# A change to a kernel

A Trainium2 kernel in Tile for eight cores. Each change is traced through the code before it is run; then its result is given, and at the end why.

## The inputs

From the reference program:

~~~python
kernel_name = 'mk_macaron_d1_jaxref_r8_9ac9f4'
~~~

The reference program's inputs, by name, type and shape, before any split over the cores:

~~~text
L0_attn_hidden_states: bfloat16 [4, 256, 512]
L0_attn_in_proj_w: bfloat16 [18560, 512]
L0_attn_conv_w: bfloat16 [10240, 1, 4]
L0_attn_conv_b: bfloat16 [10240]
L0_attn_dt_bias: bfloat16 [128]
L0_attn_D: bfloat16 [128]
L0_attn_norm_w: bfloat16 [8192]
L0_attn_out_proj_w: bfloat16 [512, 8192]
L0_ffn_base_W: bfloat16 [512, 512]
L0_ffn_router_W: bfloat16 [8, 512]
L0_ffn_lora_A: bfloat16 [8, 512, 16]
L0_ffn_lora_B: bfloat16 [8, 16, 512]
~~~

## The kernel

This version passes the check below. Parts that the changes do not touch are left out, as marked.

~~~python
import concourse.bass as bass
from concourse import mybir
AF = mybir.ActivationFunctionType
Alu = mybir.AluOpType
BF = mybir.dt.bfloat16
F32 = mybir.dt.float32
I32 = mybir.dt.int32
U32 = mybir.dt.uint32
ALL = ("core_a", "core_b", "hbm")
GROUPS = [list(range(8))]
NSLOT = 6
CONV = {(0, j): "G" for j in (8, 0, 1)}
CONV.update({(0, j): "V" for j in (9, 2, 3, 4, 5)})
CONV.update({(0, j): "P" for j in (6, 7)})
CONV.update({(1, j): "G" for j in (8, 0, 1, 2)})
CONV.update({(1, j): "V" for j in (9, 3, 4, 5, 6)})
CONV.update({(1, j): "P" for j in (7,)})
PE_TILES = sorted({j for (_, j), e in CONV.items() if e == "P"})
PE, ACT, DVE, POOL, SP = range(5)
HOP = 0.2
TABLE = 1.3
class Tmp:
    def __init__(self, tag, make):
        self.tag, self.make, self.ops, self.tile = tag, make, [], None
    def __getitem__(self, k):
        if self.tile is None:
            self.tile = self.make()
        return self.tile[k]
class Op:
    __slots__ = ("eng", "cost", "fn", "deps", "tmps", "lat", "table", "idx", "users", "rank", "unit")
class Plan:
    def __init__(self, bufs):
        self.bufs, self.ops, self.last_w, self.readers = bufs, [], {}, {}
        self.rank, self.unit = 0.0, 0
    def op(self, eng, cost, fn, r=(), w=(), after=(), lat=0.0, table=None):
        o = Op()
        o.rank, o.unit = self.rank, self.unit
        o.eng, o.cost, o.fn, o.lat, o.table, o.idx = eng, cost, fn, lat, table, len(self.ops)
        deps = set(after)
        for k in r:
            if k in self.last_w:
                deps.add(self.last_w[k])
        for k in w:
            if k in self.last_w:
                deps.add(self.last_w[k])
            deps.update(self.readers.get(k, ()))
        for k in r:
            self.readers.setdefault(k, []).append(o)
        for k in w:
            self.last_w[k] = o
            self.readers[k] = []
        deps.discard(o)
        o.deps = deps
        o.tmps = [k for k in dict.fromkeys(tuple(r) + tuple(w)) if isinstance(k, Tmp)]
        for t in o.tmps:
            t.ops.append(o)
        self.ops.append(o)
        return o
    def at(self, rank):
        self.rank = rank
        self.unit += 1
    def link(self):
        for o in self.ops:
            o.users = []
        for o in self.ops:
            for d in o.deps:
                d.users.append(o)
    def schedule(self, shift, slack):
# ... lines 69 to 78 left out
        while ready:
            best = None
            cand = []
            for o in ready:
                t = free[o.eng]
                for d in o.deps:
                    e = end[d.idx] + (HOP if d.eng != o.eng else 0.0)
                    if e > t:
                        t = e
                ok = True
                for m in o.tmps:
                    if m in taken:
# ... lines 91 to 110 left out
            if best is None:
                return None, None
            t, o = min(
                ((t, o) for t, o in cand if t <= best + slack),
# ... lines 115 to 130 left out
        if len(order) < n:
            return None, None
        return max(end), [o for _, _, o in order]
    def issue(self, tries):
        import random
# ... lines 136 to 151 left out
        for o in best[1]:
            for m in o.tmps:
                m[:]
            o.fn()
        return best[0]
def input_shard_spec():
    return {
        "L0_attn_hidden_states": (None, ALL, None),
        "L0_attn_dt_bias": (ALL,),
        "L0_attn_D": (ALL,),
        "L0_attn_norm_w": (ALL,),
        "L0_attn_out_proj_w": (None, ALL),
    }
def kernel(tc, ins, outs):
    from contextlib import ExitStack
    with ExitStack() as es:
        _body(es, tc, ins, outs)
def _body(es, tc, ins, outs):
    nc = tc.nc
    ET = mybir.EngineType
    x_d = ins["L0_attn_hidden_states"]
    w_in = ins["L0_attn_in_proj_w"]
    conv_w = ins["L0_attn_conv_w"]
    conv_b = ins["L0_attn_conv_b"]
    out = outs[0]
    const = es.enter_context(tc.sbuf_pool(name="const", bufs=1))
    work = es.enter_context(tc.sbuf_pool(name="work", bufs=2))
    small = es.enter_context(tc.sbuf_pool(name="small", bufs=4))
    dram = es.enter_context(tc.tile_pool(name="dram", bufs=1, space=bass.MemoryType.DRAM))
# ... lines 181 to 184 left out
    def mm_tile():
        return ps_mm.tile([128, 512], F32, name="mm", tag="mm")
    def tr_tile(shape):
        return ps_mm.tile(shape, BF, name="trp", tag="mm")
    xc = const.tile([128, 10, 1024], BF, name="xc")
    gs = const.tile([128, 8, 4, 2, 128], BF, name="gs")
    E = const.tile([128, NSLOT, 16, 128], BF, name="E")
    scr_n = [0]
    def scratch():
        i = scr_n[0]
        scr_n[0] += 1
        return scr[:, 128 * i : 128 * i + 128]
    wst = E[:, 0:3].rearrange("p c h l -> p (c h l)").rearrange("p (j d) -> p j d", j=12)
    wgt = E[:, 4:6].rearrange("p c h l -> p (c h l)").rearrange("p (j d) -> p j d", j=8)
    gflat = gs[:].rearrange("p j b x t -> p (j b x t)")
    wost = gflat[:, 0:4096].rearrange("p (j c) -> p j c", j=4)
    scr = gflat[:, 4096:8192].bitcast(F32)
    scs_t = const.tile([128, 2, 1024], F32, name="scs")
    scs = [scs_t[:, i, :] for i in range(2)]
    bw = gflat[:, 4096:6144].rearrange("p (j d) -> p j d", j=4)
    xin = const.tile([128, 512], BF, name="xin")
    nc.sync.dma_start(out=xin[:], in_=x_d.rearrange("b a f -> (b a) f"))
    rt_w = const.tile([8, 512], BF, name="rt_w")
    nc.scalar.dma_start(out=rt_w[:], in_=ins["L0_ffn_router_W"][:, :])
    nc.scalar.dma_start(
        out=bw, in_=ins["L0_ffn_base_W"].rearrange("(j p) d -> p j d", p=128)
    )
    nc.scalar.preload_act_table_set("natural_log_exp_and_others")
    pid = nc.sync.partition_id()
    wdt = const.tile([16, 512], BF, name="wdt")
    rl = const.tile([128, 4, 136], BF, name="rl")
    for k in range(4):
        nc.sync.dma_start(
            out=rl[:, k, 8:136].rearrange("p (e r) -> p e r", e=8),
            in_=ins["L0_ffn_lora_A"][:, 128 * k : 128 * k + 128, :].rearrange("e p r -> p e r"),
        )
    nc.sync.dma_start(out=wdt[:], in_=w_in[bass.ds(pid * 16 + 18432, 16), :])
    nc.sync.dma_start(out=wst[:, 8, :], in_=w_in[bass.ds(pid * 128 + 16384, 128), :])
    nc.sync.dma_start(out=wst[:, 9, :], in_=w_in[bass.ds(pid * 128 + 17408, 128), :])
    lb = const.tile([128, 512], BF, name="lb")
    nc.sync.dma_start(out=lb[:], in_=ins["L0_ffn_lora_B"].rearrange("e r d -> (e r) d"))
    for q in range(2):
        nc.sync.dma_start(
            out=wst[:, 4 * q : 4 * q + 4, :],
            in_=w_in[bass.ds(pid * 1024 + 8192 + 512 * q, 512), :].rearrange(
                "(j p) d -> p j d", p=128
            ),
        )
    for q in range(2):
        nc.sync.dma_start(
            out=wgt[:, 4 * q : 4 * q + 4, :],
            in_=w_in[bass.ds(pid * 1024 + 512 * q, 512), :].rearrange("(j p) d -> p j d", p=128),
        )
    dtb = const.tile([1, 8, 16], BF, name="dtb")
    nc.sync.dma_start(
        out=dtb[:], in_=ins["L0_attn_dt_bias"][:].unsqueeze(0).unsqueeze(1).to_broadcast([1, 8, 16])
    )
    cw = const.tile([128, 10, 4], BF, name="cw")
    cb = const.tile([128, 10], BF, name="cb")
    nc.sync.dma_start(
        out=cw[:, 0:8, :],
        in_=conv_w[bass.ds(pid * 1024, 1024), :, :].rearrange("(j p) o k -> p j (o k)", p=128),
    )
    for i in range(2):
        nc.sync.dma_start(
            out=cw[:, 8 + i, :],
            in_=conv_w[bass.ds(pid * 128 + 8192 + 1024 * i, 128), :, :].rearrange("p o k -> p (o k)"),
        )
    nc.sync.dma_start(
        out=cb[:, 0:8],
        in_=conv_b[bass.ds(pid * 1024, 1024)].rearrange("(j p) -> p j", p=128),
        allow_slow_non_contiguous=True,
    )
    for i in range(2):
        nc.sync.dma_start(
            out=cb[:, 8 + i : 9 + i],
            in_=conv_b[bass.ds(pid * 128 + 8192 + 1024 * i, 128)].unsqueeze(1),
        )
    nw = const.tile([128, 8], BF, name="nw")
    nc.sync.dma_start(
        out=nw[:],
        in_=ins["L0_attn_norm_w"].rearrange("(j p) -> p j", p=128),
        allow_slow_non_contiguous=True,
    )
    dcol = const.tile([128, 8], BF, name="dcol")
    dview = ins["L0_attn_D"].rearrange("(j q) -> q j", q=2)
    for q in range(2):
        nc.sync.dma_start(
            out=dcol[64 * q : 64 * q + 64, :],
            in_=dview[q].partition_broadcast(64),
            allow_slow_non_contiguous=True,
        )
    def late_loads():
        nc.vector.memset(wost[:, :, 0:1], 0.0)
        nc.sync.dma_start(
            out=wost, in_=ins["L0_attn_out_proj_w"].rearrange("(j p) c -> p j c", p=128)
        )
    zz = const.tile([128, 512], BF, name="zz")
    nc.vector.memset(zz[:], 0.0)
    def warm(n):
        pw = mm_tile()
        for _ in range(n):
            nc.tensor.matmul(pw[:], lhsT=zz[:, 0:128], rhs=zz[:], start=True, stop=True)
    warm(10)
    identf = const.tile([128, 128], F32, name="identf")
    nc.gpsimd.memset(identf[:], 1.0)
    nc.gpsimd.affine_select(
        out=identf[:], in_=identf[:], pattern=[[-1, 128]], compare_op=Alu.is_equal,
        fill=0.0, base=0, channel_multiplier=1,
    )
    ident = const.tile([128, 128], BF, name="ident")
    nc.gpsimd.tensor_copy(ident[:], identf[:])
    ones = const.tile([128, 1], BF, name="ones")
    nc.gpsimd.memset(ones[:], 1.0)
    mhalf = const.tile([128, 1], F32, name="mhalf")
    nc.gpsimd.memset(mhalf[:], -0.5)
    etile = const.tile([128, 1], F32, name="etile")
    nc.gpsimd.memset(etile[:], 2.718281828459045)
    iot8 = const.tile([128, 8], F32, name="iot8")
    nc.gpsimd.iota(
        iot8[:], pattern=[[1, 8]], base=0, channel_multiplier=0,
        allow_small_or_imprecise_dtypes=True,
    )
    ip = const.tile([128, 8], I32, name="ip")
    nc.gpsimd.iota(ip[:], pattern=[[0, 8]], base=0, channel_multiplier=1)
    tri = const.tile([128, 128], BF, name="tri")
    nc.gpsimd.memset(tri[:], 1.0)
    nc.gpsimd.affine_select(
        out=tri[:], in_=tri[:], pattern=[[1, 128]], compare_op=Alu.is_ge,
        fill=0.0, base=0, channel_multiplier=-1,
    )
    def pool_pow(dst, src):
        nc.gpsimd.tensor_tensor(dst, src, mhalf[:], op=Alu.pow)
    a8 = const.tile([128, 8], F32, name="a8")
    acol = const.tile([128, 1], F32, name="acol")
    ip2 = small.tile([128, 8], I32, name="ip2")
    nc.vector.tensor_single_scalar(ip2[:], ip[:], 15, op=Alu.bitwise_and)
    ipf = const.tile([128, 8], F32, name="ipf")
    nc.vector.tensor_copy(ipf[:], ip2[:])
    nc.vector.scalar_tensor_tensor(
        out=a8[:], in0=iot8[:], scalar=-16.0, in1=ipf[:], op0=Alu.mult, op1=Alu.subtract
    )
    nc.vector.tensor_scalar(a8[:], a8[:], -1.0, None, op0=Alu.add)
    nc.sync.dma_start(out=acol[:], in_=a8[:, bass.ds(pid, 1)])
    iota240 = scr[:, 14 * 128 : 14 * 128 + 240]
    nc.gpsimd.iota(
        iota240, pattern=[[1, 240]], base=-112, channel_multiplier=0,
        allow_small_or_imprecise_dtypes=True,
    )
    sel = const.tile([128, 240], BF, name="sel")
    def layernorm(dst, src):
        st = small.tile([128, 6], F32, name="st")
        nc.vector.bn_stats(st[:], src)
        mv = small.tile([128, 2], F32, name="mv")
        nc.vector.bn_aggr(mv[:], st[:])
        ve = small.tile([128, 1], F32, name="ve")
        nc.vector.tensor_scalar(ve[:], mv[:, 1:2], 1e-5, None, op0=Alu.add)
        rs = small.tile([128, 1], F32, name="rs")
        pool_pow(rs[:], ve[:])
        nc.vector.tensor_scalar(dst, src, mv[:, 0:1], rs[:], op0=Alu.subtract, op1=Alu.mult)
    def tr4(src):
        pt = tr_tile([128, 4, 128])
        for k in range(4):
            nc.tensor.transpose(pt[:, k, :], src[:, 128 * k : 128 * k + 128], ident[:])
        return pt
    wT = const.tile([128, 4, 18, 128], BF, name="wT")
    woT = const.tile([128, 8, 512], BF, name="woT")
    def w_unit(j, eng=None):
        pt = tr4(wst[:, j, :] if j < 10 else wgt[:, j - 10, :])
        (eng or nc.scalar.copy)(wT[:, :, j, :], pt[:])
    def wo_unit(j):
        pt = tr_tile([128, 4, 128])
        for o in range(4):
            nc.tensor.transpose(pt[:, o, :], wost[:, o, 128 * j : 128 * j + 128], ident[:])
        nc.vector.tensor_scalar(
            woT[:, j, :].rearrange("p (o q) -> p o q", o=4), pt[:], nw[:, j : j + 1], None,
            op0=Alu.mult,
        )
    def nothing():
        pass
    def ffn1(acc, src, fill):
        h = work.tile([128, 512], BF, name="h")
        layernorm(h[:], src)
        fill[0]()
        pt = tr4(h)
        hT = work.tile([128, 4, 128], BF, name="hT")
        nc.vector.tensor_copy(hT[:], pt[:])
        fill[4]()
        prl = mm_tile()
        for k in range(4):
            nc.tensor.matmul(
                prl[:, 0:136], lhsT=hT[:, k, :], rhs=rl[:, k, :], start=k == 0, stop=k == 3
            )
        fill[5]()
        nc.tensor.matmul(
            acc[:], lhsT=ident[:], rhs=xin[:], start=True, stop=False, skip_group_check=True
        )
        for k in range(4):
            nc.tensor.matmul(
                acc[:], lhsT=hT[:, k, :], rhs=bwT[:, k, :], start=False, stop=False,
                skip_group_check=True,
            )
        mx = small.tile([128, 8], F32, name="mx")
        ix = small.tile([128, 8], U32, name="ix")
        nc.vector.max(mx[:], prl[:, 0:8])
        d21 = small.tile([128, 1], F32, name="d21")
        nc.vector.tensor_sub(d21[:], mx[:, 1:2], mx[:, 0:1])
        ed = small.tile([128, 1], F32, name="ed")
        nc.gpsimd.tensor_tensor(ed[:], etile[:], d21[:], op=Alu.pow)
        nc.vector.max_index(ix[:], mx[:], prl[:, 0:8])
        ixf = small.tile([128, 2], F32, name="ixf")
        nc.vector.tensor_copy(ixf[:], ix[:, 0:2])
        fill[2]()
        o0 = small.tile([128, 8], F32, name="o0")
        nc.vector.tensor_scalar(o0[:], iot8[:], ixf[:, 0:1], None, op0=Alu.is_equal)
        den = small.tile([128, 1], F32, name="den")
        nc.vector.tensor_scalar(den[:], ed[:], 1.0, None, op0=Alu.add)
        o1 = small.tile([128, 8], F32, name="o1")
        nc.vector.tensor_scalar(
            o1[:], iot8[:], ixf[:, 1:2], ed[:], op0=Alu.is_equal, op1=Alu.mult
        )
        rec = small.tile([128, 1], F32, name="rec")
        nc.vector.reciprocal(rec[:], den[:])
        nc.vector.tensor_add(o0[:], o0[:], o1[:])
        nc.vector.tensor_scalar(o0[:], o0[:], rec[:], None, op0=Alu.mult)
        mid = work.tile([128, 8, 16], BF, name="mid")
        nc.vector.tensor_tensor(
            out=mid[:],
            in0=prl[:, 8:136].rearrange("p (e r) -> p e r", e=8),
            in1=o0[:].unsqueeze(2).to_broadcast([128, 8, 16]),
            op=Alu.mult,
        )
        pm = tr_tile([128, 128])
        nc.tensor.transpose(pm[:], mid[:].rearrange("p e r -> p (e r)"), ident[:])
        midT = work.tile([128, 128], BF, name="midT")
        nc.vector.tensor_copy(midT[:], pm[:])
        nc.tensor.matmul(
            acc[:], lhsT=midT[:], rhs=lb[:], start=False, stop=True, skip_group_check=True
        )
        fill[3]()
    bwT = const.tile([128, 4, 512], BF, name="bwT")
    zt = const.tile([128, 4, 240], BF, name="zt")
    nc.gpsimd.memset(zt[:], 0.0)
    def prep_ffn():
        prt = tr_tile([128, 4, 8])
        for k in range(4):
            nc.tensor.transpose(prt[:, k, :], rt_w[:, 128 * k : 128 * k + 128], ident[0:8, 0:8])
        nc.scalar.copy(rl[:, :, 0:8], prt[:])
    def prep_bw(lo, hi):
        for j in range(lo, hi):
            pt = tr4(bw[:, j, :])
            dst = bwT[:, :, 128 * j : 128 * j + 128]
            if j == 1:
                nc.vector.tensor_scalar(dst, pt[:], 0.5, None, op0=Alu.mult)
            else:
                nc.scalar.mul(dst, pt[:], 0.5)
    def prep_dt():
        pz = tr_tile([128, 4, 16])
        for k in range(4):
            nc.tensor.transpose(pz[:, k, :], wdt[:, 128 * k : 128 * k + 128], ident[0:16, 0:16])
        nc.scalar.copy(zt[:, :, 112:128], pz[:])
    def fill3():
        prep_dt()
        for j in (8, 9, 0, 1, 2):
            w_unit(j)
    acc1 = ps_acc.tile([128, 512], F32, name="acc")
    ffn1(
        acc1, xin[:],
        (prep_ffn, nothing, nothing, fill3, lambda: prep_bw(0, 2), lambda: prep_bw(2, 4)),
    )
    h1 = work.tile([128, 512], BF, name="h1", tag="h")
    layernorm(h1[:], acc1[:])
    hown = const.tile([128, 512], BF, name="hown")
    pt = tr4(h1)
    nc.vector.tensor_copy(hown[:].rearrange("p (k t) -> p k t", k=4), pt[:])
    x1a = const.tile([128, 512], BF, name="x1a")
    x1b = const.tile([128, 512], BF, name="x1b")
    nc.vector.tensor_copy(x1a[:], acc1[:])
    nc.vector.tensor_sub(x1b[:], acc1[:], x1a[:])
    hall = const.tile([128, 8, 512], BF, name="hall")
    with tc.collective(replica_groups=GROUPS, shared_outs=[hall[:]], sems=1) as cc:
        (recv,) = cc.sems
        inc = cc.remote_dma_broadcast_einops(
            hall[:], hown[:], remote_sem=recv, repeat="R p f -> S p R f"
        )
        cc.wait_inc(recv, inc, acquire=[hall[:]])
    hv = hall[:].rearrange("p R (k b a) -> p k b R a", k=4, b=4)
    hx = hall[:].rearrange("p R (k q a) -> p k q R a", k=4, q=8)
    for j in (3, 4, 5, 6, 7) + tuple(range(10, 18)):
        w_unit(j)
    nc.vector.tensor_scalar(sel[:], iota240, ipf[:, 0:1], None, op0=Alu.is_equal)
    cbf = const.tile([128, 10], F32, name="cbf")
    nc.vector.tensor_copy(cbf[:], cb[:])
    cwf = const.tile([128, 10, 4], F32, name="cwf")
    nc.vector.tensor_copy(cwf[:], cw[:])
    sl = const.tile([128, 8, 128], BF, name="sl")
    sr = const.tile([128, 8, 512], BF, name="sr")
    nc.gpsimd.memset(sl[:], 1.0)
    pi = small.tile([128, 8], I32, name="pi")
    nc.vector.tensor_single_scalar(pi[:], ip[:], 31, op=Alu.bitwise_and)
    pf = small.tile([128, 4], F32, name="pf")
    nc.vector.tensor_copy(pf[:], pi[:, 0:4])
    nc.vector.scalar_tensor_tensor(
        out=pf[:], in0=iot8[:, 0:4], scalar=-3.0, in1=pf[:], op0=Alu.mult, op1=Alu.add
    )
    p1 = small.tile([128, 4], F32, name="p1")
    nc.vector.tensor_scalar(p1[:], pf[:], 3.0, None, op0=Alu.is_ge)
    p2 = small.tile([128, 4], F32, name="p2")
    nc.vector.tensor_scalar(p2[:], pf[:], 6.0, None, op0=Alu.is_lt)
    nc.vector.tensor_mul(p1[:], p1[:], p2[:])
    nc.vector.tensor_copy(
        sr[:, 0, :].rearrange("p (h l) -> p h l", h=4),
        p1[:].unsqueeze(2).to_broadcast([128, 4, 128]),
    )
    for c in range(1, 8):
        nc.vector.tensor_copy(sr[:, c, :], sr[:, 0, :])
    dg = const.tile([128, len(PE_TILES), 4, 128], BF, name="dg")
    for j in PE_TILES:
        for k in range(4):
            nc.vector.tensor_scalar(
                dg[:, PE_TILES.index(j), k, :], ident[:], cw[:, j, k : k + 1], None, op0=Alu.mult
            )
    dD = const.tile([128, 8, 128], BF, name="dD")
    for j in range(8):
        nc.vector.tensor_scalar(dD[:, j, :], ident[:], dcol[:, j : j + 1], None, op0=Alu.mult)
    onesr = const.tile([1, 128], BF, name="onesr")
    nc.gpsimd.memset(onesr[:], 1.0)
    onesf = scratch()
    nc.gpsimd.memset(onesf, 1.0)
    p = const.tile([128, 10, 4, 260], BF, name="p")
    nc.gpsimd.memset(p[:, :, :, 0:4], 0.0)
    two = lambda ap: ap.rearrange("p (b t) -> p b t", b=2)
    perm = lambda ap: ap.rearrange("p (S x a) -> p x S a", S=4, x=2)
    plan = Plan(
        {
            "mm": 3, "big": 2, "acc": 1, "cvt": 1, "xT": 2, "G": 2, "BT": 2,
            "xs": 2, "prev": 2, "yg": 2, "sq": 2, "snd": 2, "small": 4, "h": 2, "hT": 2, "mid": 2,
            "midT": 2,
        }
    )
    op = plan.op
    def mm(shape=(128, 512), dt=F32):
        return Tmp("mm", lambda: ps_mm.tile(list(shape), dt, name="mm", tag="mm"))
    def big(shape):
        return Tmp("big", lambda: ps_big.tile(list(shape), F32, name="big", tag="big"))
    def wk(tag, shape, dt=BF):
        return Tmp(tag, lambda: work.tile(list(shape), dt, name=tag, tag=tag))
    def sm(shape, dt=F32, tag="sm"):
        return small.tile(list(shape), dt, name=tag)
    xdt, axd, exd, lxd, dt, ldt, dA, ecs, dw = (scratch() for _ in range(9))
    cs = const.tile([128, 128], F32, name="cs")
    v = const.tile([128, 128], F32, name="v")
    pdt = mm()
    def f():
        for c in range(8):
            b, hf = c // 2, c % 2
            for k in range(4):
                nc.tensor.matmul(
                    pdt[:, 0:128],
                    lhsT=zt[:, k, 112 - 16 * c : 240 - 16 * c],
                    rhs=hv[:, k, b, 4 * hf : 4 * hf + 4, :],
                    start=(c == 0 and k == 0),
                    stop=False,
                )
        nc.tensor.matmul(
            pdt[:, 0:128], lhsT=dtb[:].rearrange("p c h -> p (c h)"), rhs=onesr[:],
            start=False, stop=True,
        )
    dt_mm = op(PE, 2.2, f, w=[pdt])
    op(DVE, 0.2, lambda: nc.vector.tensor_copy(xdt, pdt[:, 0:128]), r=[pdt], w=["xdt"])
    op(DVE, 0.2, lambda: nc.vector.scalar_tensor_tensor(
        out=axd, in0=xdt, scalar=-1.0, in1=xdt, op0=Alu.mult, op1=Alu.min), r=["xdt"], w=["axd"])
    op(SP, 0.5, late_loads, r=["xdt"], w=["wost"], lat=6.0)
    op(ACT, 0.2, lambda: nc.scalar.activation(exd, axd, AF.Exp), r=["axd"], w=["exd"], table="e")
    op(ACT, 0.2, lambda: nc.scalar.activation(lxd, exd, AF.Ln, bias=1.0), r=["exd"], w=["lxd"],
       table="e")
    def f():
        nc.vector.scalar_tensor_tensor(
            out=dt, in0=xdt, scalar=0.0, in1=lxd, op0=Alu.max, op1=Alu.add
        )
        nc.vector.tensor_scalar(dt, dt, 0.001, 100.0, op0=Alu.max, op1=Alu.min)
    op(DVE, 0.5, f, r=["xdt", "lxd"], w=["dt"])
    op(ACT, 0.2, lambda: nc.scalar.activation(ldt, dt, AF.Ln), r=["dt"], w=["ldt"], table="e")
    def f():
        nc.vector.tensor_scalar(dA, dt, acol[:], None, op0=Alu.mult)
        nc.vector.tensor_tensor_scan(
            out=cs[:], data0=onesf, data1=dA, initial=0.0, op0=Alu.mult, op1=Alu.add
        )
    op(DVE, 0.7, f, r=["dt"], w=["cs"])
    op(DVE, 0.2, lambda: nc.vector.tensor_sub(v[:], ldt, cs[:]), r=["ldt", "cs"], w=["v"])
    spl = const.tile([128, 2, 3, 128], BF, name="spl")
    d_cs = dram.tile([3, 128, 128], BF, name="d_cs")
    d_v = dram.tile([4, 4, 3, 8, 128], BF, name="d_v")
    def split3(src, i):
        rem = src
        for t in range(3):
            nc.vector.tensor_copy(spl[:, i, t, :], rem)
            if t < 2:
                r = scratch()
                nc.vector.tensor_sub(r, rem, spl[:, i, t, :])
                rem = r
    op(DVE, 1.4, lambda: split3(cs[:], 0), r=["cs"], w=["spl0"])
    op(DVE, 1.4, lambda: split3(v[:], 1), r=["v"], w=["spl1"])
    def f():
        nc.sync.dma_start(out=d_cs[:].rearrange("t p l -> p t l"), in_=spl[:, 0])
    op(SP, 0.5, f, r=["spl0"], w=["dcs"], lat=2.0)
    def f():
        for t in range(3):
            nc.sync.dma_start(
                out=d_v[:, :, t].rearrange("g h c l -> c (g h) l"), in_=spl[:, 1, t, :]
            )
    op(SP, 1.3, f, r=["spl1"], w=["dv"], lat=2.0)
    def f():
        for t in range(3):
            nc.sync.dma_start(
                out=sr[:].rearrange("(g r) c f -> g r c f", r=32)[:, t],
                in_=d_cs[t].rearrange("(c g h) l -> g c (h l)", c=8, g=4),
            )
    op(SP, 1.3, f, r=["dcs"], w=["sr"], lat=2.0)
    def f():
        for g in range(4):
            nc.sync.dma_start(
                out=sl[32 * g + 3 : 32 * g + 15, :, :],
                in_=d_v[g].rearrange("h t c l -> (h t) c l"),
            )
# ... lines 610 to 613 left out
    ecsT = const.tile([128, 128], F32, name="ecsT")
    dwT = const.tile([128, 128], BF, name="dwT")
    pe1 = mm()
    def f():
        nc.tensor.transpose(pe1[:, 0:128], ecs, identf[:])
        nc.tensor.transpose(pe1[:, 128:256], dw, identf[:])
    op(PE, 0.5, f, r=["ecs", "dw"], w=[pe1])
    scr_ops = list(plan.ops)
    def f():
        nc.vector.tensor_copy(ecsT[:], pe1[:, 0:128])
        nc.vector.tensor_copy(dwT[:], pe1[:, 128:256])
# ... lines 625 to 628 left out
        def f():
            for k in range(4):
                for hf in range(2):
                    nc.tensor.matmul(
                        pp[:, hf, :], lhsT=wT[:, k, j, :], rhs=hv[:, k, 2 * hf : 2 * hf + 2],
                        start=k == 0, stop=k == 3,
                    )
# ... lines 636 to 640 left out
    def wo_plan(j):
        pt = mm((128, 4, 128), BF)
        def f():
            for o in range(4):
                nc.tensor.transpose(pt[:, o, :], wost[:, o, 128 * j : 128 * j + 128], ident[:])
        wost_ops.append(op(PE, 0.3, f, r=["wost"], w=[pt]))
        op(DVE, 0.39, lambda: nc.vector.tensor_scalar(
            woT[:, j, :].rearrange("p (o q) -> p o q", o=4), pt[:], nw[:, j : j + 1], None,
            op0=Alu.mult), r=[pt], w=["woT%d" % j])
    exp_ops, seg_ops = [], []
    def seg(c, q):
        pg = big([128, 2, 512])
        buf = scs[(2 * c + q) % 2]
        def f():
            for g in range(2):
                hg = 2 * q + g
                nc.tensor.matmul(
                    pg[:, g, :],
                    lhsT=sl[32 * hg : 32 * hg + 15, c, :],
                    rhs=sr[32 * hg : 32 * hg + 15, c, :],
                    start=True, stop=True, tile_position=(32 * hg, 0),
                )
        seg_ops.append(op(PE, 0.65, f, r=["sl", "sr"], w=[pg]))
# ... lines 664 to 669 left out
))
    def conv(hf, j):
        win = lambda k: p[:, j, 2 * hf : 2 * hf + 2, 1 + k : 257 + k]
        dst = xc[:, j, 512 * hf : 512 * hf + 512]
        wc = lambda k: cwf[:, j, k : k + 1]
        how = CONV[hf, j]
        key, raw, src = "xc%d_%d" % (hf, j), "raw%d_%d" % (hf, j), "p%d" % j
        if how == "P":
            pc = mm()
            def f():
                for k in range(4):
                    nc.tensor.matmul(
                        pc[:], lhsT=dg[:, PE_TILES.index(j), k, :], rhs=win(k),
                        start=k == 0, stop=k == 3,
                    )
            op(PE, 1.05, f, r=[src], w=[pc])
            op(ACT, 0.57, lambda: nc.scalar.activation(
                dst, pc[:], AF.Silu, bias=cbf[:, j : j + 1]), r=[pc], w=[key], table="s")
            return
        if how == "V":
            t = Tmp("cvt", lambda: work.tile([128, 4, 512], BF, name="cvt", bufs=1))
            def f():
                nc.vector.tensor_scalar(
                    two(t[:, 3]), win(3), wc(3), cbf[:, j : j + 1], op0=Alu.mult, op1=Alu.add
                )
                for k in range(3):
                    nc.vector.tensor_scalar(two(t[:, k]), win(k), wc(k), None, op0=Alu.mult)
            op(DVE, 1.1, f, r=[src], w=[t])
            def f():
                nc.vector.tensor_tensor(t[:, 0:2], t[:, 0:2], t[:, 2:4], op=Alu.add)
# ... lines 700 to 702 left out
        else:
            def f():
                t = work.tile([128, 512], F32, name="cgt", bufs=1)
                nc.gpsimd.tensor_scalar(
                    two(t[:]), win(3), wc(3), cbf[:, j : j + 1], op0=Alu.mult, op1=Alu.add
                )
                for k in range(3):
                    q = work.tile([128, 512], F32, name="cgq", bufs=1)
                    nc.gpsimd.tensor_scalar(
                        two(q[:]), win(k), wc(k), 0.0, op0=Alu.mult, op1=Alu.add
                    )
                    nc.gpsimd.tensor_tensor(t[:] if k < 2 else dst, t[:], q[:], op=Alu.add)
            op(POOL, 6.95, f, r=[src], w=[raw])
        op(ACT, 0.52, lambda: nc.scalar.activation(dst, dst, AF.Silu), r=[raw], w=[key],
           table="s")
    def gate(hf, j):
        pp = mm()
        def f():
            for k in range(4):
                nc.tensor.matmul(
                    pp[:], lhsT=wT[:, k, 10 + j, :], rhs=hx[:, k, 4 * hf : 4 * hf + 4],
                    start=k == 0, stop=k == 3,
                )
        op(PE, 1.05, f, after=[dt_mm], w=[pp])
# ... lines 727 to 730 left out
    rcv = const.tile([128, 8, 512], BF, name="rcv")
    xTs, prevs, ygs, yos = {}, {}, {}, {}
    xkeys = lambda hf, js=range(10): ["xc%d_%d" % (hf, j) for j in js]
    def prep(c):
# ... lines 735 to 740 left out
        op(PE, 0.15, lambda: nc.tensor.matmul(
            pcb[:, 0:128], lhsT=xc[:, 8, tok], rhs=xc[:, 9, tok], start=True, stop=True),
            r=xkeys(hb, (8, 9)) + [G], w=[pcb])
        op(DVE, 0.2, lambda: nc.vector.tensor_tensor(
            out=G[:], in0=pcb[:, 0:128], in1=tri[:], op=Alu.mult), r=[pcb], w=[G])
        M = E[:, c % NSLOT]
        op(DVE, 1.14, lambda: nc.vector.tensor_tensor(
            out=M, in0=M, in1=G[:].unsqueeze(1).to_broadcast([128, 16, 128]), op=Alu.mult),
            r=[G], w=["E%d_0" % (c % NSLOT), "E%d_1" % (c % NSLOT)])
        def f():
            for j in range(8):
                nc.tensor.transpose(px[:, j, :], xc[:, j, tok], ident[:])
        op(PE, 0.55, f, r=xkeys(hb, range(8)) + [xT], w=[px, "px"])
        op(ACT, 0.9, lambda: nc.scalar.copy(xT[:], px[:].rearrange("p j t -> p (j t)")),
           r=[px], w=[xT])
        if hf == 0:
            pb, BT, xs = mm((128, 128), BF), wk("BT", [128, 128]), wk("xs", [128, 16, 64])
            op(PE, 0.07, lambda: nc.tensor.transpose(pb[:], xc[:, 8, tok], ident[:]),
               r=xkeys(hb, (8,)) + [BT], w=[pb])
            op(DVE, 0.13, lambda: nc.vector.tensor_copy(BT[:], pb[:]), r=[pb], w=[BT])
            op(DVE, 1.14, lambda: nc.vector.tensor_tensor(
                out=xs[:],
                in0=xT[:].rearrange("p (h q) -> p h q", h=16),
                in1=dwT[:, 16 * c : 16 * c + 16].unsqueeze(2).to_broadcast([128, 16, 64]),
                op=Alu.mult), r=[xT, "dwT"], w=[xs, "xs"])
            pst, prev = big([128, 1024]), wk("prev", [128, 1024])
            prevs[b] = prev
            def f():
                xsf = xs[:].rearrange("p h q -> p (h q)")
                for q in range(2):
                    nc.tensor.matmul(
                        pst[:, 512 * q : 512 * q + 512], lhsT=BT[:],
                        rhs=xsf[:, 512 * q : 512 * q + 512], start=True, stop=True,
                    )
            op(PE, 0.55, f, r=[BT, xs, prev], w=[pst])
            op(ACT, 0.9, lambda: nc.scalar.copy(prev[:], pst[:]), r=[pst], w=[prev])
    def main(c):
# ... lines 778 to 781 left out
        if hf == 1:
            pyo, yo, prev = big([128, 1024]), wk("xs", [128, 16, 64]), prevs[b]
            def f():
                for q in range(2):
                    nc.tensor.matmul(
                        pyo[:, 512 * q : 512 * q + 512], lhsT=xc[:, 9, tok],
                        rhs=prev[:, 512 * q : 512 * q + 512], start=True, stop=True,
                    )
            op(PE, 0.55, f, r=[prev, yo] + xkeys(hb, (9,)), w=[pyo, "xs"])
            yop = op(DVE, 1.14, lambda: nc.vector.tensor_tensor(
                out=yo[:],
                in0=pyo[:].rearrange("p (h q) -> p h q", h=16),
                in1=ecsT[:, 16 * c : 16 * c + 16].unsqueeze(2).to_broadcast([128, 16, 64]),
                op=Alu.mult), r=[pyo, "ecsT"], w=[yo])
        else:
            ygs[b] = wk("yg", [128, 8, 2, 128])
        py, yg = big([128, 8, 128]), ygs[b]
        def f():
            for j in range(8):
                nc.tensor.matmul(
                    py[:, j, :], lhsT=dD[:, j, :], rhs=perm(xc[:, j, tok]),
                    start=j % 4 == 0, stop=False, skip_group_check=True,
                )
            if hf == 1:
                yof = yo[:].rearrange("p h q -> p (h q)")
                for j in range(8):
                    nc.tensor.matmul(
                        py[:, j, :], lhsT=yof[:, 128 * j : 128 * j + 128], rhs=perm(ident[:]),
                        start=False, stop=False, skip_group_check=True,
                    )
            for j in range(8):
                for q in range(2):
                    nc.tensor.matmul(
                        py[64 * q : 64 * q + 64, j, :],
                        lhsT=xT[:, 128 * j + 64 * q : 128 * j + 64 * q + 64],
                        rhs=perm(M[:, 2 * j + q, :]),
                        start=False, stop=True, skip_group_check=True,
                        tile_position=(0, 64 * q),
                    )
# ... lines 821 to 823 left out
        for xx in range(2) if c == 7 else (None,):
            xs_ = slice(0, 2) if xx is None else slice(xx, xx + 1)
            op(DVE, 1.14 if xx is None else 0.6, lambda xs_=xs_: nc.vector.tensor_tensor(
                out=yg[:, :, xs_, s],
                in0=py[:].rearrange("p j (x t) -> p j x t", x=2)[:, :, xs_, :],
                in1=gs[:, :, b, xs_, s],
                op=Alu.mult), r=[py, yg] + ["gs%d_%d" % (hb, j) for j in range(8)],
                w=["yg%d_%d_%d" % (b, hf, x) for x in ((0, 1) if xx is None else (xx,))])
    def outproj(b, xx):
# ... lines 833 to 838 left out
        def f():
            for j in range(8):
                nc.tensor.matmul(
                    po[:], lhsT=yg[:, j, xx, :], rhs=woT[:, j, :], start=j == 0, stop=j == 7
                )
            for j in range(8):
                nc.tensor.matmul(
                    pss[:, 0:1], lhsT=sq[:, j, :], rhs=ones[:], start=j == 0, stop=j == 7
                )
        op(PE, 2.3, f, r=yk + [sq, snd] + ["woT%d" % j for j in range(8)], w=[po, pss, "po"])
        st = {}
        def f():
            st["ms"] = sm([128, 1], tag="ms")
            nc.vector.tensor_scalar(
                st["ms"][:], pss[:, 0:1], 1.0 / 1024, 1e-5, op0=Alu.mult, op1=Alu.add
            )
        op(DVE, 0.07, f, r=[pss], w=["ms%d" % u])
        def f():
            st["rs"] = sm([128, 1], tag="rso")
            pool_pow(st["rs"][:], st["ms"][:])
        op(POOL, 0.55, f, r=["ms%d" % u], w=["rs%d" % u])
        op(ACT, 0.57, lambda: nc.scalar.mul(snd[:], po[:], st["rs"][:]), r=[po, "rs%d" % u], w=[snd])
        def f():
            dst = rcv[:, u, :]
            with tc.collective(replica_groups=GROUPS, shared_outs=[dst], sems=1) as cc:
                (rv,) = cc.sems
                n = cc.remote_dma_broadcast_einops(
                    dst, snd[:], remote_sem=rv, rearrange="R (S a) f -> S (R a) f"
                )
                cc.wait_inc(rv, n, acquire=[dst])
# ... lines 869 to 871 left out
    def ffn2(half):
        acc = Tmp("acc", lambda: ps_acc.tile([128, 512], F32, name="acc"))
        def f():
            for i, t in enumerate((x1a, x1b)):
                nc.tensor.matmul(
                    acc[:], lhsT=ident[:], rhs=t[:], start=i == 0, stop=False,
                    skip_group_check=True,
                )
        op(PE, 0.55, f, w=[acc])
        for u in range(6, 8) if half else range(6):
            if u == 7:
                warms = Tmp("mm", lambda: ps_mm.tile([128, 512], F32, name="mm", tag="mm"))
                def f():
                    for _ in range(6):
                        nc.tensor.matmul(
                            warms[:], lhsT=zz[:, 0:128], rhs=zz[:], start=True, stop=True
                        )
                op(PE, 1.6, f, r=["rcv6"], w=[warms, acc])
            op(PE, 0.27, lambda u=u: nc.tensor.matmul(
                acc[:], lhsT=sel[:, 112 - 16 * u : 240 - 16 * u], rhs=rcv[:, u, :],
                start=False, stop=False, skip_group_check=True), r=["rcv%d" % u], w=[acc])
        h, hT = wk("h", [128, 512]), wk("hT", [128, 4, 128])
        op(DVE, 2.7, lambda: layernorm(h[:], acc[:]), r=[acc], w=[h])
        pt = mm((128, 4, 128), BF)
        def f():
            for k in range(4):
                nc.tensor.transpose(pt[:, k, :], h[:, 128 * k : 128 * k + 128], ident[:])
        op(PE, 0.3, f, r=[h, hT], w=[pt])
        op(DVE, 0.33, lambda: nc.vector.tensor_copy(hT[:], pt[:]), r=[pt], w=[hT])
        prl, st = mm(), {}
        def f():
            for k in range(4):
                nc.tensor.matmul(
                    prl[:, 0:136], lhsT=hT[:, k, :], rhs=rl[:, k, :], start=k == 0, stop=k == 3
                )
        op(PE, 0.4, f, r=[hT], w=[prl])
        def f():
            for k in range(4):
                nc.tensor.matmul(
                    acc[:], lhsT=hT[:, k, :], rhs=bwT[:, k, :], start=False, stop=False,
                    skip_group_check=True,
                )
        op(PE, 1.05, f, r=[hT], w=[acc])
        n = "f%d" % half
        def f():
            st["mx"], st["ix"] = sm([128, 8], tag="mx"), sm([128, 8], U32, tag="ix")
            st["d21"], st["ixf"] = sm([128, 1], tag="d21"), sm([128, 2], tag="ixf")
            nc.vector.max(st["mx"][:], prl[:, 0:8])
            nc.vector.tensor_sub(st["d21"][:], st["mx"][:, 1:2], st["mx"][:, 0:1])
        op(DVE, 0.3, f, r=[prl], w=[n + "d"])
        def f():
            st["ed"] = sm([128, 1], tag="ed")
            nc.gpsimd.tensor_tensor(st["ed"][:], etile[:], st["d21"][:], op=Alu.pow)
        op(POOL, 0.55, f, r=[n + "d"], w=[n + "e"])
        def f():
            nc.vector.max_index(st["ix"][:], st["mx"][:], prl[:, 0:8])
            nc.vector.tensor_copy(st["ixf"][:], st["ix"][:, 0:2])
            st["o0"] = sm([128, 8], tag="o0")
            nc.vector.tensor_scalar(
                st["o0"][:], iot8[:], st["ixf"][:, 0:1], None, op0=Alu.is_equal
            )
        op(DVE, 0.5, f, r=[prl, n + "d"], w=[n + "o"])
        mid, midT = wk("mid", [128, 8, 16]), wk("midT", [128, 128])
        def f():
            ed, o0 = st["ed"], st["o0"]
            den, o1, rec = sm([128, 1], tag="den"), sm([128, 8], tag="o1"), sm([128, 1], tag="rec")
            nc.vector.tensor_scalar(den[:], ed[:], 1.0, None, op0=Alu.add)
            nc.vector.tensor_scalar(
                o1[:], iot8[:], st["ixf"][:, 1:2], ed[:], op0=Alu.is_equal, op1=Alu.mult
            )
            nc.vector.reciprocal(rec[:], den[:])
            nc.vector.tensor_add(o0[:], o0[:], o1[:])
            nc.vector.tensor_scalar(o0[:], o0[:], rec[:], None, op0=Alu.mult)
            nc.vector.tensor_tensor(
                out=mid[:],
                in0=prl[:, 8:136].rearrange("p (e r) -> p e r", e=8),
                in1=o0[:].unsqueeze(2).to_broadcast([128, 8, 16]),
                op=Alu.mult,
            )
        op(DVE, 1.0, f, r=[prl, n + "e", n + "o"], w=[mid])
        pm = mm((128, 128), BF)
        op(PE, 0.07, lambda: nc.tensor.transpose(
            pm[:], mid[:].rearrange("p e r -> p (e r)"), ident[:]), r=[mid, midT], w=[pm])
        op(DVE, 0.13, lambda: nc.vector.tensor_copy(midT[:], pm[:]), r=[pm], w=[midT])
        op(PE, 0.27, lambda: nc.tensor.matmul(
            acc[:], lhsT=midT[:], rhs=lb[:], start=False, stop=True, skip_group_check=True),
            r=[midT], w=[acc])
        rows = slice(96, 128) if half else slice(0, 96)
        op(DVE, 0.6, lambda: nc.vector.tensor_copy(x3[rows, :], acc[rows, :]),
           r=[acc], w=["x3%d" % half])
        def f():
            with tc.collective(replica_groups=GROUPS, shared_outs=[fin[rows]], sems=1) as cc:
                (rv,) = cc.sems
                n = cc.remote_dma_broadcast_einops(
                    fin[rows], x3[rows, :], remote_sem=rv, repeat="R p f -> S p R f"
                )
                cc.wait_inc(rv, n, acquire=[fin[rows]])
        op(POOL, 3.0, f, r=["x3%d" % half], w=["fin%d" % half],
           after=[o for o in plan.ops if o.eng == PE and o in gate_ops])
        def f():
            for b in (3,) if half else range(3):
                eng = nc.sync
                eng.dma_start(
                    out=out[b].rearrange("(R a) f -> a R f", R=8), in_=fin[32 * b : 32 * b + 32]
                )
        op(SP, 0.8, f, r=["fin%d" % half], w=["out%d" % half], lat=3.0)
    at = plan.at
# ... lines 979 to 984 left out
    def segs(c, r):
        for q in range(2):
            at(r + 1.3 * q)
            seg(c, q)
# ... lines 989 to 1018 left out
~~~

## The check

Each version is built for the chip and then run in the instruction-level simulator with its race detector on. The run must end, and the outputs must be finite and agree with the reference within bounds. A version can fail by a data race, a semaphore race, a deadlock, NaN or inf, wrong values, a read of memory that it has not written, or a refusal by the build. The simulator fills memory that was never written with NaN and refuses most reads of bytes that still belong to an earlier tile. Tile gives a tile its slot at its first write; tiles of one tag take their slots in the order in which the code first writes them, while other ready work may be reordered; a deadlock over slots is found when the kernel is built. The race detector takes semaphore waits and drains, with what follows from them, as order. Queue order serves between TensorE's matmuls and transposes, except in the row-tile case below; on another engine it does not order a compute instruction's write after an earlier compute instruction's read, whatever the distance. It also counts as data races, when nothing orders them, two engines on one PSUM bank and 32-partition quadrant, reads included; two matmuls from different row tiles of one tiling mode into one bank and quadrant; and two Pool instructions in which different Q7 cores both read or both write the same 16 partitions, the cores being counted from each operand's start partition. A wait on an engine's compute instruction covers its earlier compute instructions. Most reads of SBUF or PSUM bytes last written under another tensor's name are refused, padding included.

## Change 1, to the kernel above

~~~diff
--- before.py
+++ after.py
@@ -209,20 +209,29 @@
     nc.scalar.dma_start(
         out=bw, in_=ins["L0_ffn_base_W"].rearrange("(j p) d -> p j d", p=128)
     )
+    rl = const.tile([128, 4, 136], BF, name="rl")
+    rla = const.tile([128, 8, 64], BF, name="rla")
+    nc.scalar.dma_start(
+        out=rla[:], in_=ins["L0_ffn_lora_A"].rearrange("e (p k) r -> p e (k r)", k=4)
+    )
+    lb = const.tile([128, 512], BF, name="lb")
+    nc.scalar.dma_start(out=lb[:], in_=ins["L0_ffn_lora_B"].rearrange("e r d -> (e r) d"))
+    srow = const.tile([18, 128], BF, name="srow")
+    drow = const.tile([1, 16], BF, name="drow")
+    dtb = const.tile([1, 8, 16], BF, name="dtb")
+    nc.scalar.dma_start(
+        out=dtb[:], in_=ins["L0_attn_dt_bias"][:].unsqueeze(0).unsqueeze(1).to_broadcast([1, 8, 16])
+    )
+    nc.scalar.dma_start(
+        out=srow[10:18, :], in_=ins["L0_attn_norm_w"].rearrange("(j p) -> j p", p=128)
+    )
+    nc.scalar.dma_start(out=drow[:], in_=ins["L0_attn_D"][:].unsqueeze(0))
     nc.scalar.preload_act_table_set("natural_log_exp_and_others")
     pid = nc.sync.partition_id()
     wdt = const.tile([16, 512], BF, name="wdt")
-    rl = const.tile([128, 4, 136], BF, name="rl")
-    for k in range(4):
-        nc.sync.dma_start(
-            out=rl[:, k, 8:136].rearrange("p (e r) -> p e r", e=8),
-            in_=ins["L0_ffn_lora_A"][:, 128 * k : 128 * k + 128, :].rearrange("e p r -> p e r"),
-        )
     nc.sync.dma_start(out=wdt[:], in_=w_in[bass.ds(pid * 16 + 18432, 16), :])
     nc.sync.dma_start(out=wst[:, 8, :], in_=w_in[bass.ds(pid * 128 + 16384, 128), :])
     nc.sync.dma_start(out=wst[:, 9, :], in_=w_in[bass.ds(pid * 128 + 17408, 128), :])
-    lb = const.tile([128, 512], BF, name="lb")
-    nc.sync.dma_start(out=lb[:], in_=ins["L0_ffn_lora_B"].rearrange("e r d -> (e r) d"))
     for q in range(2):
         nc.sync.dma_start(
             out=wst[:, 4 * q : 4 * q + 4, :],
@@ -235,44 +244,24 @@
             out=wgt[:, 4 * q : 4 * q + 4, :],
             in_=w_in[bass.ds(pid * 1024 + 512 * q, 512), :].rearrange("(j p) d -> p j d", p=128),
         )
-    dtb = const.tile([1, 8, 16], BF, name="dtb")
+    wrow = const.tile([10, 512], BF, name="wrow")
     nc.sync.dma_start(
-        out=dtb[:], in_=ins["L0_attn_dt_bias"][:].unsqueeze(0).unsqueeze(1).to_broadcast([1, 8, 16])
-    )
-    cw = const.tile([128, 10, 4], BF, name="cw")
-    cb = const.tile([128, 10], BF, name="cb")
+        out=wrow[0:8, :],
+        in_=conv_w[bass.ds(pid * 1024, 1024), :, :].rearrange("(j p) o k -> j (p o k)", p=128),
+    )
     nc.sync.dma_start(
-        out=cw[:, 0:8, :],
-        in_=conv_w[bass.ds(pid * 1024, 1024), :, :].rearrange("(j p) o k -> p j (o k)", p=128),
+        out=srow[0:8, :], in_=conv_b[bass.ds(pid * 1024, 1024)].rearrange("(j p) -> j p", p=128)
     )
     for i in range(2):
         nc.sync.dma_start(
-            out=cw[:, 8 + i, :],
-            in_=conv_w[bass.ds(pid * 128 + 8192 + 1024 * i, 128), :, :].rearrange("p o k -> p (o k)"),
-        )
-    nc.sync.dma_start(
-        out=cb[:, 0:8],
-        in_=conv_b[bass.ds(pid * 1024, 1024)].rearrange("(j p) -> p j", p=128),
-        allow_slow_non_contiguous=True,
-    )
-    for i in range(2):
+            out=wrow[8 + i : 9 + i, :],
+            in_=conv_w[bass.ds(pid * 128 + 8192 + 1024 * i, 128), :, :]
+            .rearrange("p o k -> (p o k)")
+            .unsqueeze(0),
+        )
         nc.sync.dma_start(
-            out=cb[:, 8 + i : 9 + i],
-            in_=conv_b[bass.ds(pid * 128 + 8192 + 1024 * i, 128)].unsqueeze(1),
-        )
-    nw = const.tile([128, 8], BF, name="nw")
-    nc.sync.dma_start(
-        out=nw[:],
-        in_=ins["L0_attn_norm_w"].rearrange("(j p) -> p j", p=128),
-        allow_slow_non_contiguous=True,
-    )
-    dcol = const.tile([128, 8], BF, name="dcol")
-    dview = ins["L0_attn_D"].rearrange("(j q) -> q j", q=2)
-    for q in range(2):
-        nc.sync.dma_start(
-            out=dcol[64 * q : 64 * q + 64, :],
-            in_=dview[q].partition_broadcast(64),
-            allow_slow_non_contiguous=True,
+            out=srow[8 + i : 9 + i, :],
+            in_=conv_b[bass.ds(pid * 128 + 8192 + 1024 * i, 128)].unsqueeze(0),
         )
     def late_loads():
         nc.vector.memset(wost[:, :, 0:1], 0.0)
@@ -294,6 +283,8 @@
     )
     ident = const.tile([128, 128], BF, name="ident")
     nc.gpsimd.tensor_copy(ident[:], identf[:])
+    onesr = const.tile([1, 128], BF, name="onesr")
+    nc.gpsimd.memset(onesr[:], 1.0)
     ones = const.tile([128, 1], BF, name="ones")
     nc.gpsimd.memset(ones[:], 1.0)
     mhalf = const.tile([128, 1], F32, name="mhalf")
@@ -332,6 +323,10 @@
         allow_small_or_imprecise_dtypes=True,
     )
     sel = const.tile([128, 240], BF, name="sel")
+    nc.gpsimd.tensor_copy(
+        rl[:, :, 8:136].rearrange("p k (e r) -> p k e r", e=8),
+        rla[:].rearrange("p e (k r) -> p k e r", k=4),
+    )
     def layernorm(dst, src):
         st = small.tile([128, 6], F32, name="st")
         nc.vector.bn_stats(st[:], src)
@@ -342,6 +337,13 @@
         rs = small.tile([128, 1], F32, name="rs")
         pool_pow(rs[:], ve[:])
         nc.vector.tensor_scalar(dst, src, mv[:, 0:1], rs[:], op0=Alu.subtract, op1=Alu.mult)
+    def tr4s(src):
+        pt = tr_tile([128, 4, 128])
+        for k in range(4):
+            nc.tensor.transpose(
+                pt[:, k, :], src.rearrange("p (q k) -> p k q", k=4)[:, k, :], ident[:]
+            )
+        return pt
     def tr4(src):
         pt = tr_tile([128, 4, 128])
         for k in range(4):
@@ -366,7 +368,7 @@
         h = work.tile([128, 512], BF, name="h")
         layernorm(h[:], src)
         fill[0]()
-        pt = tr4(h)
+        pt = tr4s(h[:])
         hT = work.tile([128, 4, 128], BF, name="hT")
         nc.vector.tensor_copy(hT[:], pt[:])
         fill[4]()
@@ -428,11 +430,13 @@
     def prep_ffn():
         prt = tr_tile([128, 4, 8])
         for k in range(4):
-            nc.tensor.transpose(prt[:, k, :], rt_w[:, 128 * k : 128 * k + 128], ident[0:8, 0:8])
+            nc.tensor.transpose(
+                prt[:, k, :], rt_w[:].rearrange("p (q k) -> p k q", k=4)[:, k, :], ident[0:8, 0:8]
+            )
         nc.scalar.copy(rl[:, :, 0:8], prt[:])
     def prep_bw(lo, hi):
         for j in range(lo, hi):
-            pt = tr4(bw[:, j, :])
+            pt = tr4s(bw[:, j, :])
             dst = bwT[:, :, 128 * j : 128 * j + 128]
             if j == 1:
                 nc.vector.tensor_scalar(dst, pt[:], 0.5, None, op0=Alu.mult)
@@ -473,10 +477,28 @@
     for j in (3, 4, 5, 6, 7) + tuple(range(10, 18)):
         w_unit(j)
     nc.vector.tensor_scalar(sel[:], iota240, ipf[:, 0:1], None, op0=Alu.is_equal)
+    psm = tr_tile([128, 64])
+    for k in range(4):
+        nc.tensor.transpose(
+            psm[:, 10 * k : 10 * k + 10],
+            wrow[:].rearrange("j (p k) -> j k p", k=4)[:, k, :],
+            ident[0:10, 0:10],
+        )
+    nc.tensor.transpose(psm[:, 40:58], srow[:], ident[0:18, 0:18])
+    pdc = mm_tile()
+    nc.tensor.matmul(pdc[:, 0:16], lhsT=onesr[:], rhs=drow[:], start=True, stop=True)
+    cwf = const.tile([128, 10, 4], F32, name="cwf")
+    nc.vector.tensor_copy(cwf[:], psm[:, 0:40].rearrange("p (k j) -> p j k", k=4))
     cbf = const.tile([128, 10], F32, name="cbf")
-    nc.vector.tensor_copy(cbf[:], cb[:])
-    cwf = const.tile([128, 10, 4], F32, name="cwf")
-    nc.vector.tensor_copy(cwf[:], cw[:])
+    nc.vector.tensor_copy(cbf[:], psm[:, 40:50])
+    nw = const.tile([128, 8], F32, name="nw")
+    nc.vector.tensor_copy(nw[:], psm[:, 50:58])
+    dcol = const.tile([128, 8], F32, name="dcol")
+    for q in range(2):
+        nc.vector.tensor_copy(
+            dcol[64 * q : 64 * q + 64, :],
+            pdc[64 * q : 64 * q + 64, 0:16].rearrange("p (j q) -> p q j", q=2)[:, q, :],
+        )
     sl = const.tile([128, 8, 128], BF, name="sl")
     sr = const.tile([128, 8, 512], BF, name="sr")
     nc.gpsimd.memset(sl[:], 1.0)
@@ -502,13 +524,11 @@
     for j in PE_TILES:
         for k in range(4):
             nc.vector.tensor_scalar(
-                dg[:, PE_TILES.index(j), k, :], ident[:], cw[:, j, k : k + 1], None, op0=Alu.mult
+                dg[:, PE_TILES.index(j), k, :], ident[:], cwf[:, j, k : k + 1], None, op0=Alu.mult
             )
     dD = const.tile([128, 8, 128], BF, name="dD")
     for j in range(8):
         nc.vector.tensor_scalar(dD[:, j, :], ident[:], dcol[:, j : j + 1], None, op0=Alu.mult)
-    onesr = const.tile([1, 128], BF, name="onesr")
-    nc.gpsimd.memset(onesr[:], 1.0)
     onesf = scratch()
     nc.gpsimd.memset(onesf, 1.0)
     p = const.tile([128, 10, 4, 260], BF, name="p")
@@ -895,7 +915,9 @@
         pt = mm((128, 4, 128), BF)
         def f():
             for k in range(4):
-                nc.tensor.transpose(pt[:, k, :], h[:, 128 * k : 128 * k + 128], ident[:])
+                nc.tensor.transpose(
+                    pt[:, k, :], h[:].rearrange("p (q k) -> p k q", k=4)[:, k, :], ident[:]
+                )
         op(PE, 0.3, f, r=[h, hT], w=[pt])
         op(DVE, 0.33, lambda: nc.vector.tensor_copy(hT[:], pt[:]), r=[pt], w=[hT])
         prl, st = mm(), {}
~~~

### Trace

1. Hunks in order.
 (a) Scalar-queue loads of `rla`, `lb`, `dtb`, `srow[10:18]`, `drow`; the four `rl` loads and the sync `lb` load go.
 (b) `wrow` and `srow[0:10]` on sync replace `cw`, `cb`, `nw`, `dcol`.
 (c) `onesr` moves up.
 (d) A Pool copy goes from `rla` to `rl[:, :, 8:136]`.
 (e) `tr4s` is added and used in `ffn1`, `prep_bw` and, written out, in `prep_ffn` and `ffn2`.
 (f) `psm` and `pdc` (tag "mm") produce `cwf`, `cbf`, `nw`, `dcol`.
 (g) `dg` takes `cwf`.

2. Is the new feature order consistent? `"e (p k) r -> p e (k r)"` gives `rla[p,e,16k+r] = A[e,4p+k,r]`. The Pool copy puts it at `rl[p,k,8+16e+r]`: first k=0,e=0 from columns 0..15; middle k=2,e=4 from 32..47 to 72..87; last k=3,e=7 from 48..63 to 120..135. `tr4s` gives `hT[q,k,t] = h[t,4q+k]`. Router columns become `rt_w[e,4q+k]`, and `bwT[q,k,128j+o]` takes column 4q+k of `bw`. Every contraction pairs feature 4q+k with itself. `ffn2` has the same transposes. `h1`, `hown` and `w_unit` keep `tr4`, whose order is 128k+p on both sides. The values close.

3. Is the Pool copy legal and ordered? Both operands are SBUF, partition dim first, three free dims (4, 8, 16). All cores keep their own partitions. Columns 0:8 come from `nc.scalar.copy(rl[:, :, 0:8], prt[:])`, disjoint from 8:136, and Tile orders both before the `prl` matmuls. No unwritten column remains.

4. Are the row tiles fully written? `wrow` rows 0..7 come from one DMA, 8 and 9 from i=0 and i=1. `srow` rows 0..7, 8, 9 are on sync and 10..17 on scalar. `drow` has 16 values, the same 16 the old `dview` split. `pid` is used only by sync DMAs. Reads of 10 and 18 partitions meet no unwritten row.

5. Transposes into `psm`: k=0 columns 0..9, k=2 20..29, k=3 30..39, then 40..57. The Trainium skill's PSUM page says a 2-byte transpose writes pairs as 4-byte words; counts 10 and 18 are even and byte starts 0, 20, 40, 60, 80 are multiples of 4. Each also clears the bank's bits, but nothing accumulates there. Columns 58..63 are never read. Closed.

6. Do the unpacks match? `wrow[j,4p+k]` is tap k of channel p, so `psm[p,10k+j]` feeds `cwf[p,j,k]` through `"p (k j) -> p j k"`. `cbf` takes 40..49 and `nw` 50..57. `pdc[p,h] = 1.0*D[h]` with contraction of one partition; `dcol` for q=1 takes partitions 64..127, columns 1,3,..,15, as the old `(j q)` view did. DVE reads one PSUM tensor per instruction; start partitions 0 and 64 agree on both sides.

7. Slots: `psm` and `pdc` are written by PE after the `w_unit` tiles and freed by DVE copies that need PE's transposes and matmul, which need the DMAs, `ident` and `onesr`. `sel` on DVE does not wait on them. No cycle and no shared bank. `onesr` is now written earlier, before both the `pdc` and dt matmuls.

8. Are removed names still used? `cw` in `dg` became `cwf`; `cb` fed only `cbf` in the printed lines; the left-out lines of xproj and conv cannot be checked.

9. Space. The const tiles are many and large, so the bytes per partition before the change are added, with small ones padded to 32.
 xc 20480, gs 16384, E 24576, scs 8192: 69632.
 xin, rt_w, wdt, lb, zz: 5120, total 74752. rl 1088: 75840.
 wT 18432, woT 8192, bwT 4096, zt 1920: 108480.
 hown, x1a, x1b 3072; hall 8192; sl and sr 10240: 129984.
 dg and dD 4096; p 20800; rcv 8192: 163072.
 spl 1536; cs, v, ecsT 1536; dwT 256; dtb, onesr, tri, ident 1024; identf 512; sel 480: 168416.
 cwf 160, cbf 64, cw 96, cb, nw, dcol 96, eight small tiles 256: 169088.

10. Work pool: h 2048, hT 2048, mid 512, midT 512, cvt 4096, cgt 2048, cgq 2048, xT 4096, G 512, BT 512, xs 4096, prev 4096, yg 8192, snd 2048 and sq 4096, the last two (and xT and G) by the way they are indexed with two buffers: 40960. Small pool: about 20 tags, 4 buffers, 32 bytes: 2560. Total about 212608.

11. The Trainium skill's SBUF page gives 224 KiB less 16 KiB of DMA scratch, about 208 KiB, which is 212992 bytes. That leaves about 384 bytes before the change, if `x3` and `fin`, whose definitions are left out, reuse other tiles. `fin` waiting on `gate_ops` fits a reuse of `hall`.

12. Growth: rla 1024, wrow 1024, srow 256, drow 32, less cw 96 and cb 32; nw and dcol stay within their padding. That is +2208, giving about 214816, over by about 1824. Without padding of small tiles the sum is roughly 213.4 thousand bytes, still over by a few hundred. The short tiles `wrow`, `srow` and `drow` count fully, since partial-partition tiles reserve their bytes on all partitions.

13. Correction to the certainty of step 12: `x3`, `fin`, `sq` and `xT` are allocated in unprinted lines, and the limit is stated as approximate. If `x3` is its own tile, the padded total already passes 208 KiB in a kernel that builds, so the usable limit or padding would differ. The overflow is therefore likely rather than certain.

14. Weighing: data, order, PSUM pairing and slots all close. The riskiest new access otherwise, the stepped transpose of `wrow`, closes on the rows written in step 4. What remains is the const pool growing by about 2.2 KB against a few hundred bytes of visible slack. The forecast is a build refusal for lack of SBUF space; a pass is the alternative should the actual limit leave more room.

Verdict before the run: the build refuses it (chance of passing: 45 in 100).

### Result

The version was refused by the build.

~~~text
ValueError: Not enough space for pool "small" with 2.5 kb per partition, max_allocated=0 in MemoryType.SB. There was 0.5625 kb per partition left
Pool allocated at kernel.py:212
~~~

## Trying a fix

Steps 9 to 14 found this fault; step 12 counts the growth. The message asks 2.5 kb (2560 bytes) for pool "small" and reports 0.5625 kb (576 bytes) left, so 1984 bytes are missing. The new `rla` and `wrow` tiles hold 1024 bytes each: placing both in idle parts of `E` supplies 2048.

~~~diff
--- before.py
+++ after.py
@@ -211,7 +211,7 @@
     )
     rl = const.tile([128, 4, 136], BF, name="rl")
-    rla = const.tile([128, 8, 64], BF, name="rla")
+    rla = wst[:, 10, :].rearrange("p (e c) -> p e c", e=8)
     nc.scalar.dma_start(
-        out=rla[:], in_=ins["L0_ffn_lora_A"].rearrange("e (p k) r -> p e (k r)", k=4)
+        out=rla, in_=ins["L0_ffn_lora_A"].rearrange("e (p k) r -> p e (k r)", k=4)
     )
     lb = const.tile([128, 512], BF, name="lb")
@@ -245,5 +245,5 @@
             in_=w_in[bass.ds(pid * 1024 + 512 * q, 512), :].rearrange("(j p) d -> p j d", p=128),
         )
-    wrow = const.tile([10, 512], BF, name="wrow")
+    wrow = wst[:, 11, :]
     nc.sync.dma_start(
         out=wrow[0:8, :],
@@ -326,5 +326,5 @@
     nc.gpsimd.tensor_copy(
         rl[:, :, 8:136].rearrange("p k (e r) -> p k e r", e=8),
-        rla[:].rearrange("p e (k r) -> p k e r", k=4),
+        rla.rearrange("p e (k r) -> p k e r", k=4),
     )
     def layernorm(dst, src):
@@ -482,5 +482,5 @@
         nc.tensor.transpose(
             psm[:, 10 * k : 10 * k + 10],
-            wrow[:].rearrange("j (p k) -> j k p", k=4)[:, k, :],
+            wrow[0:10, :].rearrange("j (p k) -> j k p", k=4)[:, k, :],
             ident[0:10, 0:10],
         )
~~~

`wst` has twelve rows of 512, and the printed loads and `w_unit` use only rows 0 to 9. Rows 10 and 11 lie in `E[:, 2]`, outside `wgt`, and their reads stand before the plan rewrites `E`, so Tile orders the reuse. Freeing 2048 bytes leaves 64 after pool "small". A later SBUF pool in a left-out line, or a fault that the refusal hid, is the remaining risk; a pass is likely. Chance of passing: 84 in 100.

The patched version passed the check.

The run confirms that the patched version builds and passes the check; it was not run on a chip. The patch cures the fault for the check and keeps all of the change. It gives up separate bytes: later writes that touch `E[:, 2, 8:16]` now also depend on the Pool copy and the `wrow` transposes. `E[:, 3]`, outside both `wst` and `wgt`, is another place visible in the printed code.

## Why change 1 failed

The padded bytes per partition of all SBUF pools open together have to fit together, and by the Trainium skill's page "SBUF — State Buffer" about 208 KiB of a partition is usable. Growth of 2208 bytes against a shortage of 1984 means that, with 32-byte padding, the kernel before the change had 224 bytes spare. Only that small reserve let it build.

On a chip. The build refuses this version, so no program exists and nothing reaches a chip.

The trace in hindsight. Steps 9 to 12 decided it, and the growth of 2208 bytes is right. Step 12's "over by about 1824" is false: the shortage is 1984. The difference of 160 bytes comes from step 11's "about 384 bytes", where 224 was spare. That estimate rested on left-out lines: the shapes of `sq`, `xT`, `G` and `snd`, and the guess that `x3` and `fin` reuse other tiles. It also took the skill page's approximate 208 KiB as exact. The message does not show which of these is off. Step 1 (b) is also false in a detail that decides nothing: the sync loads replace only `cw` and `cb`, while the values of `nw` and `dcol` come from `srow[10:18]` and `drow`, which (a) lists on the scalar queue.

Step 10's 2560 for the small pool is confirmed. Step 13's doubt about padding is settled for that pool, since its 20 names without padding would need less; the exact limit stays unstated. The passing run agrees with steps 2 to 7 on values, transpose pairing and slots, since the patched version keeps those lines and moves only the two stagings.

To carry over. When a change adds tiles in a nearly full SBUF, add every SBUF pool open at the same time, each tag's largest tile in padded bytes times that tag's buffers, counting a tile on few partitions at its full free size.
